# A change to a kernel

A Trainium2 kernel in raw Bass. Each change is traced through the code before it is run; then its result is given, and at the end why.

## The inputs

From the reference program:

~~~python
kernel_name = 'mk_xattn_seq_d4_seqx_r8_687a22'
~~~

The reference program's inputs, by name, type and shape:

~~~text
x: float32 [4, 256, 256]
ctx_2048: float32 [4, 64, 256]
mask_BxS2_ik0: int32 [4, 64]
mask_BxS2_bf1: bool [4, 64]
L0_xattn_q_w: float32 [256, 256]
L0_xattn_q_b: float32 [256]
L0_xattn_kv_w: float32 [256, 512]
L0_xattn_kv_b: float32 [512]
L0_xattn_out_w: float32 [256, 256]
L0_xattn_out_b: float32 [256]
L0_xattn_postnorm_w: float32 [256]
L0_xattn_mlp_w1: float32 [256, 1024]
L0_xattn_mlp_b1: float32 [1024]
L0_xattn_mlp_w2: float32 [1024, 256]
L0_xattn_mlp_b2: float32 [256]
L1_xattn_ln1_scale: float32 [256]
L1_xattn_ln1_offset: float32 [256]
L1_xattn_wq1: float32 [256, 2048]
L1_xattn_bq1: float32 [2048]
L1_xattn_wk1: float32 [256, 2048]
L1_xattn_bk1: float32 [2048]
L1_xattn_wv1: float32 [256, 2048]
L1_xattn_bv1: float32 [2048]
L1_xattn_wo1: float32 [2048, 256]
L1_xattn_bo1: float32 [256]
L1_xattn_bias_k1: float32 [1, 1, 16, 128]
L1_xattn_bias_v1: float32 [1, 1, 16, 128]
L1_xattn_ln2_scale: float32 [256]
L1_xattn_ln2_offset: float32 [256]
L1_xattn_wq2: float32 [256, 2048]
L1_xattn_bq2: float32 [2048]
L1_xattn_wk2: float32 [256, 2048]
L1_xattn_bk2: float32 [2048]
L1_xattn_wv2: float32 [256, 2048]
L1_xattn_bv2: float32 [2048]
L1_xattn_wo2: float32 [2048, 256]
L1_xattn_bo2: float32 [256]
L1_xattn_bias_k2: float32 [1, 1, 16, 128]
L1_xattn_bias_v2: float32 [1, 1, 16, 128]
L1_xattn_ln_mlp_scale: float32 [256]
L1_xattn_ln_mlp_offset: float32 [256]
L1_xattn_w_fc1: float32 [256, 1024]
L1_xattn_b_fc1: float32 [1024]
L1_xattn_w_fc2: float32 [1024, 256]
L1_xattn_b_fc2: float32 [256]
L2_xattn_ln1_w: float32 [256]
L2_xattn_ln1_b: float32 [256]
L2_xattn_q_w: float32 [256, 256]
L2_xattn_q_b: float32 [256]
L2_xattn_k_w: float32 [256, 256]
L2_xattn_k_b: float32 [256]
L2_xattn_v_w: float32 [256, 256]
L2_xattn_v_b: float32 [256]
L2_xattn_cproj_w: float32 [256, 256]
L2_xattn_cproj_b: float32 [256]
L2_xattn_ln2_w: float32 [256]
L2_xattn_ln2_b: float32 [256]
L2_xattn_fc_w: float32 [256, 1024]
L2_xattn_fc_b: float32 [1024]
L2_xattn_proj_w: float32 [1024, 256]
L2_xattn_proj_b: float32 [256]
L3_xattn_ln1_scale: float32 [256]
L3_xattn_ln1_offset: float32 [256]
L3_xattn_wq1: float32 [256, 2048]
L3_xattn_bq1: float32 [2048]
L3_xattn_wk1: float32 [256, 2048]
L3_xattn_bk1: float32 [2048]
L3_xattn_wv1: float32 [256, 2048]
L3_xattn_bv1: float32 [2048]
L3_xattn_wo1: float32 [2048, 256]
L3_xattn_bo1: float32 [256]
L3_xattn_bias_k1: float32 [1, 1, 16, 128]
L3_xattn_bias_v1: float32 [1, 1, 16, 128]
L3_xattn_ln2_scale: float32 [256]
L3_xattn_ln2_offset: float32 [256]
L3_xattn_wq2: float32 [256, 2048]
L3_xattn_bq2: float32 [2048]
L3_xattn_wk2: float32 [256, 2048]
L3_xattn_bk2: float32 [2048]
L3_xattn_wv2: float32 [256, 2048]
L3_xattn_bv2: float32 [2048]
L3_xattn_wo2: float32 [2048, 256]
L3_xattn_bo2: float32 [256]
L3_xattn_bias_k2: float32 [1, 1, 16, 128]
L3_xattn_bias_v2: float32 [1, 1, 16, 128]
L3_xattn_ln_mlp_scale: float32 [256]
L3_xattn_ln_mlp_offset: float32 [256]
L3_xattn_w_fc1: float32 [256, 1024]
L3_xattn_b_fc1: float32 [1024]
L3_xattn_w_fc2: float32 [1024, 256]
L3_xattn_b_fc2: float32 [256]
~~~

## The kernel

This version passes the check below. Parts that the changes do not touch are left out, as marked.

~~~python
import numpy as np
from contextlib import ExitStack
import concourse.bass as bass
from concourse import mybir
F32 = mybir.dt.float32
F32R = mybir.dt.float32r
I32 = mybir.dt.int32
U8 = mybir.dt.uint8
ACT = mybir.ActivationFunctionType
ALU = mybir.AluOpType
AX = mybir.AxisListType
P = 128
D = 256
DH = D // P
B = 4
S = 256
C = 64
TOK = B * S
TILES = TOK // P
H = 16
PAIRS = H // 2
HD = 16
HK = 128
# ... lines 24 to 26 left out
MASKED = -1.0e30
# ... lines 28 to 31 left out
ATTN = [("L1", 1), ("L1", 2), ("L3", 1), ("L3", 2)]
COLS = {}
def _col(name, n):
    COLS[name] = (sum(w for _, w in COLS.values()), n)
# ... lines 36 to 38 left out
for _l in ("L1", "L3"):
    _col(f"{_l}_ln_mlp_scale", DH)
    _col(f"{_l}_ln_mlp_offset", DH)
    _col(f"{_l}_b_fc1", FT)
_col("L0_q_b", DH)
_col("L0_k_b", DH)
_col("L0_v_b", DH)
_col("L0_postnorm_w", DH)
# ... lines 47 to 54 stand in the diff
_col("zero", DH)
NCOLS = sum(w for _, w in COLS.values())
ROWS = ["L0_out_b", "L0_mlp_b2", "L1_b_fc2", "L2_cproj_b", "L2_proj_b", "L3_b_fc2"]
UPDATES = [("L0", TILES), ("M0", B), ("T0", TILES), ("T1", TILES), ("M1", B),
           ("L2", TILES), ("M2", B), ("T2", TILES), ("T3", TILES), ("M3", B)]
def rows_before(phase):
    n = 0
    for name, k in UPDATES:
        if name == phase:
            return n
        n += k
    return n
# ... lines 67 to 73 left out
def build(nc, t):
    ctx = ExitStack()
    with ctx:
        def sb(name, shape, dt=F32):
            return ctx.enter_context(nc.sbuf_tensor(name, shape, dt))
        def sem(name):
            return ctx.enter_context(nc.semaphore(name))
        x = sb("x", [P, TILES, D])
        ctxT = sb("ctxT", [P, 2, DH, B * C])
        cols = sb("cols", [P, NCOLS])
# ... lines 84 to 97 stand in the diff
        arena_r = overlay("arena_r", [P, 16384], F32R)
        arena = sb("arena", [P, 16384])
        A = arena[:, 0:8192].rearrange("p (d g r s k) -> p d g r s k", d=DH, g=2, r=PAIRS, s=4)
        VW = arena[:, 8192:16384].rearrange("p (b r n) -> p b r n", b=B, r=PAIRS)
        oT0 = arena[:, 0:2 * 2 * DH * P].rearrange("p (k u d n) -> p k u d n", k=2, u=2, d=DH)
# ... lines 103 to 113 left out
        PN = H * C + H
        prob = sb("prob", [P, 2, PN])
        wq = sb("wq", [P, 2, 2, D], F32R)
# ... lines 117 to 123 stand in the diff
        kvd = sb("kvd", [P, 2, 4 * H])
        rho = sb("rho", [P, 2])
        vacc = sb("vacc", [P, D])
        crow = sb("crow", [P, D])
        bo = sb("bo", [1, 5, D])
# ... lines 129 to 135 stand in the diff
        w2L = overlay("w2L", [P, FT, D], F32R)
        w2 = sb("w2", [P, FT, D])
# ... lines 138 to 143 left out
        hT = sb("hT", [P, 2, DH, 2 * P])
        hH = sb("hH", [P, 2, DH, 2 * P], F32R)
        stat = sb("stat", [P, 2, 2, 6])
        mv = sb("mv", [P, 2, 2, 2])
# ... lines 148 to 153 stand in the diff
        early_slots = pT_all[:, :].rearrange("p (k n) -> p k n", k=4)
        def pT0(n):
# ... lines 156 to 158 left out
            if k == 4:
                return arena[:, 1024:1024 + VT0 * P]
            at = 2 * 4 * KEYS0 + (k - 5) * VT0 * P
            return late_slots[:, at:at + VT0 * P]
        mx = sb("mx", [P, 2, H])
        mx2 = sb("mx2", [P, 2, H])
# ... lines 165 to 172 stand in the diff
        hidH = arena_r[:, 5632:9728].rearrange("p (k f n) -> p k f n", k=2, f=FT)
        ps = ctx.enter_context(nc.psum_tensor("ps", [P, 8, 512], F32))
# ... lines 175 to 184 left out
        in_l2 = sem("in_l2")
        in_ring = [sem(f"in_ring{i}") for i in range(RING)]
        stored = sem("stored")
        pool_set = sem("pool_set")
        consts_ready = sem("consts_ready")
        mask_ready = sem("mask_ready")
        kvd_ready = sem("kvd_ready")
        xb_ready = sem("xb_ready")
        proj_ps = sem("proj_ps")
        proj_act = sem("proj_act")
        proj_dve = sem("proj_dve")
# ... lines 196 to 232 left out
        zT_ps = sem("zT_ps")
        h_ready = sem("h_ready")
# ... lines 235 to 240 stand in the diff
        p_half = sem("p_half")
        e_ready = sem("e_ready")
# ... lines 243 to 247 left out
        rows_done = sem("rows_done")
        kc_clear = sem("kc_clear")
        q_ps = sem("q_ps")
        q_ready = sem("q_ready")
        pv_ps = sem("pv_ps")
        oT_ready = sem("oT_ready")
# ... lines 254 to 267 left out
        def col(name, i=0, n=1):
            at = COLS[name][0] + i
            return cols[:, at:at + n]
        PASSES = ((0, 0), (0, 1), (1, 0))
# ... lines 272 to 286 stand in the diff
        def base0_out(t):
            bank = 7 - t if t < 4 else 7
            return ps[:, bank, 0:S] if t % 2 else ps[:, bank, 0:KEYS0]
        def v0_out(b, j):
# ... lines 291 to 296 stand in the diff
        def _(sp):
            sp.dma_start(w0, t["w0"]).then_inc(in_base, 16)
            sp.dma_start(kinT[:, :, 0, :], t["kinT"][:, :, 0, :]).then_inc(in_base, 16)
            sp.dma_start(cols[:, :], t["cols"]).then_inc(in_vec, 16)
            sp.dma_start(mask_i[:, :], t["mask_i"]).then_inc(in_vec, 16)
            sp.dma_start(mask_u[:, :], t["mask_u"]).then_inc(in_vec, 16)
            sp.dma_start(bo[:, :, :], t["bo"]).then_inc(in_vec, 16)
            sp.dma_start(arena[:, 10752:11264].rearrange("p (d n) -> p d n", d=DH), t["vw0"]).then_inc(in_vw0, 16)
            def load_mlp(l):
                if l > 0:
                    sp.wait_ge(rows_done, rows_before(f"M{l - 1}") + B)
                sp.dma_start(w1[:, :, :], t["w1"][l]).then_inc(in_w1, 16)
                sp.dma_start(w2[:, :, :], t["w2"][l]).then_inc(in_w2, 16)
            def load_keys(a):
# ... lines 311 to 313 left out
                for h in range(H):
# ... lines 315 to 318 left out
                    sp.dma_start(ring[:, n % RING, :], t["heads"][a, h]).then_inc(in_ring[n % RING], 16)
            def spread0(b, m):
# ... lines 321 to 338 left out
                for block, part in enumerate((0, 0, 1)):
                    for e in range(2):
                        at = 32 * block + 16 * e
# ... lines 342 to 367 left out
            sp.dma_start(wp2, t["wp2"]).then_inc(in_l2, 16)
            sp.dma_start(vw2, t["vw2"]).then_inc(in_l2, 16)
            sp.wait_ge(rows_done, rows_before("M1"))
            sp.dma_start(ctxD, t["ctxD"]).then_inc(in_l2, 16)
            load_mlp(2)
            sp.wait_ge(rows_done, rows_before("M2"))
# ... lines 374 to 376 left out
            for b in range(B):
                sp.wait_ge(rows_done, rows_before("M3") + b + 1)
# ... lines 379 to 381 left out
        def _(pool):
            g = nc.gpsimd
# ... lines 384 to 395 stand in the diff
            g.memset(sums_of[C:P, HD:2 * HD], 1.0).then_inc(pool_set, 1)
            pool.wait_ge(pool_set, 10)
            g.memset(neg_half[:, :], -0.5).then_inc(consts_ready, 1)
            pool.wait_ge(consts_ready, 1)
            def add_row(dst, n, name):
                g.tensor_tensor(dst[:, n, :], x[:, n, :], brow[:, ROWS.index(name), :], ALU.add).then_inc(xb_ready, 1)
            pool.wait_ge(in_vec, 64)
            def keys(a, heads):
                scale, shift = lnb[:, a % 2, 0, 0:D], lnb[:, a % 2, 1, 0:D]
                for h in heads:
                    n = a * H + h
                    k = n % 2
                    if h == 0:
                        pool.wait_ge(in_ln, 16 * (a + 1))
                        g.tensor_tensor(shift, shift, scale, ALU.subtract).then_inc(g_ready, 1)
# ... lines 411 to 413 left out
                    g.tensor_tensor(u[:, k, :], ring[:, n % RING, 512:768], scale, ALU.mult).then_inc(u_ready, 1)
# ... lines 415 to 419 left out
                    else:
                        pool.wait_ge(vacc_ready, n)
                        g.tensor_tensor(vacc[:, :], vacc[:, :], vpart[:, k, :], ALU.add).then_inc(vacc_ready, 1)
            def split_weights(l, j):
                c, high = j // 2, j % 2 == 0
                part = slice(c % 2 * 512, c % 2 * 512 + 512)
                two = slice(2 * (c - 4), 2 * (c - 4) + 2)
# ... lines 427 to 459 left out
            def tokens(a):
                for n in range(TILES):
# ... lines 462 to 467 left out
                    g.tensor_tensor(x[:, n, :], x[:, n, :], crow[:, :], ALU.add).then_inc(xb_ready, 1)
                    pool.wait_ge(rinv_ready, 8 * a + n + 1)
                    pm = prob[:, k, 0:HALF].rearrange("p (h c) -> p h c", c=C)
# ... lines 471 to 477 left out
            def mlp_rows(l, name):
                for b in range(B):
# ... lines 480 to 485 left out
                    for pair in range(FT // 2):
                        two = slice(2 * pair, 2 * pair + 2)
                        pool.wait_ge(hid_ready, (l * B + b) * FT + 2 * pair + 2)
                        g.tensor_tensor(hidL[:, (b + 1) % 2, two, :], hid[:, (b + 1) % 2, two, :], hidH[:, b % 2, two, :].bitcast(F32),
# ... lines 490 to 496 stand in the diff
            keys(0, range(2))
            power("T0", 2, 1)
# ... lines 499 to 530 left out
        @block.tensor
        def _(pe):
# ... lines 533 to 546 stand in the diff
                        mm(o[:, 0:D], ones[0:1, :], bo[:, 4, :], start=False, stop=True).then_inc(proj_ps, 1)
            def turn_m(l, b):
# ... lines 549 to 552 left out
                for d in range(DH):
                    for u in range(2):
                        at = d * 256 + u * P
# ... lines 556 to 576 left out
            def down(l, b):
# ... lines 578 to 582 left out
                for u in range(2):
                    at = slice(u * P, (u + 1) * P)
# ... lines 585 to 592 left out
            def attend0():
# ... lines 594 to 602 left out
                def values_of(b, j):
                    o = v0_out(b, j)
                    if j < 2:
                        for v in range(2):
                            for d in range(DH):
                                at = C * j + v * P
# ... lines 609 to 641 left out
                def values(n):
                    pe.wait_ge(pt0_ready, n + 4)
                    if n % 16 == 0:
                        pe.wait_ge(v0_ready, 3 * (n // 16) + 3)
                    if n % 8 == 0 and n > 0:
                        pe.wait_ge(o0_ready, n // 8)
                    for c in range(VT0):
                        for i in range(n, n + 4):
                            b, r, u = step0(i)
                            at = slice(32 * (r % 4), 32 * (r % 4) + 32)
                            last = mm(ps[at, 6, u * P:(u + 1) * P], V0[:, b, c, r, :], pT0(i)[:, c * P:(c + 1) * P],
                                      start=(c == 0), stop=(c == VT0 - 1))
                    last.then_inc(pv0_ps, 1)
                def output(g):
                    if g == 0:
                        pe.wait_ge(in_w0, 16 * 4)
                    pe.wait_ge(o0_ready, 2 * (g // 2 + 1))
                    bank = 6 if g == TILES - 2 else 7
                    for d in range(DH):
                        last = mm(ps[:, bank, 256:512], oT0[:, g // 2 % 2, g % 2, d, :], ow0[:, d, :],
                                  start=(d == 0), stop=(d == 1))
                    last.then_inc(o_ps, 1)
# ... lines 664 to 776 left out
            def tokens(a, seq):
# ... lines 778 to 809 left out
                def output(g):
                    n, k, b = base + g, g % 2, g // 2
                    pe.wait_ge(pT_act, n + 1)
                    if g == 0:
                        pe.wait_ge(crow_ready, a + 1)
                    else:
                        pe.wait_ge(rows_done, rows_before(f"T{a}") + g)
                    for c in range(PAIRS):
                        last = mm(ps[:, 6, 0:D], pT[:, k, c, :], VW[:, b, c, :], start=(c == 0), stop=(c == PAIRS - 1))
                    last.then_inc(o_ps, 1)
# ... lines 820 to 823 left out
                for i in range(1, TILES + 1):
# ... lines 825 to 828 left out
                    if i + 1 < TILES:
                        if a % 2 == 1 and i == TILES - 2:
                            pe.wait_ge(h_ready, base + TILES)
                            turn_m(a, 0)
                        scores(i + 1)
                    elif a % 2 == 1:
                        if i == TILES - 1:
                            turn_m(a, 1)
                            pe.wait_ge(s_used, base + TILES - 1)
                            up(a, 0, range(0, 4))
                        else:
                            pe.wait_ge(s_used, base + TILES)
                            up(a, 0, range(4, FT))
                    else:
                        if i == TILES - 1:
                            pe.wait_ge(s_used, base + TILES - 1)
                            heads_kv(a + 1, 0)
                        else:
                            turn_p(TILES - 1)
                            heads_kv(a + 1, 1)
# ... lines 849 to 877 stand in the diff
                    pe.wait_ge(e_ready, n + 1)
                    pe.wait_ge(pT_act, n)
                    for c in range(PAIRS):
                        last = nc.tensor.transpose(ps[:, 5 + c // 4, (c % 4) * P:(c % 4 + 1) * P],
                                                   prob[:, k, c * P:(c + 1) * P], ident[:, :])
                    last.then_inc(pT_ps, 1)
                def values(g):
                    n, k, b = base + g, g % 2, g // 2
# ... lines 886 to 940 stand in the diff
                    if i == 1 and l == 2:
                        up(l, i, range(0, 6))
                        pe.wait_ge(rows_done, rows_before(f"M{l}"))
                        up(l, i, range(6, FT))
                    elif i < B:
# ... lines 946 to 950 left out
                    if i == 1:
                        pe.wait_ge(rows_done, rows_before(f"M{l}"))
# ... lines 953 to 966 left out
            tokens(3, 4)
# ... lines 968 to 991 stand in the diff
            def base0(t):
                m, w = t // 2 % 2, t % 2
                b, at = t // 4, slice(KEYS0, KEYS0 + S) if w else slice(0, KEYS0)
# ... lines 995 to 999 left out
                a_(HL[:, m, 0, at], base0_out(t), ACT.Identity,
                   bias=qb0[:, m:m + 1] if w else col("L0_k_b", m)).then_inc(base_copied, 1)
# ... lines 1002 to 1011 left out
            def exp0(n):
# ... lines 1013 to 1017 left out
                for e in range(2):
                    last = a_(prob0[:, n % 4, e * KEYS0:(e + 1) * KEYS0], ps[:, 2 * (n % 2) + e, 0:KEYS0], ACT.Exp,
                              bias=nb[:, n % 2, e:e + 1], scale=-1.0, accum_out=sm[:, n % 2, e:e + 1])
                last.then_inc(p0_ready, 1)
            def values0(half):
# ... lines 1023 to 1026 left out
                a_(oT0[:, b % 2, :, d, :], ps[:, 6, 0:2 * P].rearrange("p (u n) -> p u n", u=2), ACT.Identity,
                   bias=col("L0_v_b", d)).then_inc(o0_ready, 1)
            MLP = (("L0_postnorm_w", "zero", "L0_mlp_b1", ACT.Gelu_apprx_tanh),
# ... lines 1030 to 1032 left out
            def turned_m(l, b):
                n, k = l * B + b, b % 2
                scale, offset, _, _ = MLP[l]
                act.wait_ge(zmT_ps, n + 1)
                for dst in (hT, hH):
                    for d in range(DH):
                        last = a_(dst[:, k, d, :], ps[:, turn_bank(l, b), d * 256:(d + 1) * 256], ACT.Identity,
                                  scale=col(scale, d), bias=col(offset, d))
                last.then_inc(hm_ready, 1)
            def gelus(l, b, fs):
                n = l * B + b
                _, _, bias, gelu = MLP[l]
# ... lines 1045 to 1078 left out
            def plus_one(n):
                at = 256 if n % TILES == 1 else 0
                act.wait_ge(zT_ps, n + (2 if n % TILES == 0 else 1))
                a_(hT[:, n % 2, :, 0:P], ps[:, 7, at:at + D].rearrange("p (d n) -> p d n", d=DH), ACT.Identity,
                   bias=ones[:, 0:1]).then_inc(h_ready, 1)
            def scaled(n, scale, offset, bank=7):
                k = n % 2
                act.wait_ge(zT_ps, n + 1)
                for d in range(DH):
                    last = a_(hT[:, k, d, 0:P], ps[:, bank, d * P:(d + 1) * P], ACT.Identity,
                              scale=col(scale, d), bias=col(offset, d))
                last.then_inc(h_ready, 1)
# ... lines 1091 to 1127 left out
            def tokens(a, seq):
                base = seq * TILES
                scale = float(HK) ** -0.5
# ... lines 1131 to 1137 left out
                for g in range(TILES):
                    n, k = base + g, g % 2
                    act.wait_ge(sub_half, 8 * a + g + 1)
                    a_(prob[:, k, 0:HALF], prob[:, k, 0:HALF], ACT.Exp, scale=-scale).then_inc(e_half, 1)
                    act.wait_ge(s_used, n + 1)
                    a_(prob[:, k, HALF:H * C], prob[:, k, HALF:H * C], ACT.Exp, scale=-scale)
                    act.wait_ge(mx2_ready, 8 * a + g + 1)
                    a_(prob[:, k, H * C:PN], mx2[:, k, :], ACT.Exp, scale=-scale).then_inc(e_ready, 1)
# ... lines 1146 to 1154 left out
                turned_p(TILES - 1)
                if a % 2 == 1:
# ... lines 1157 to 1183 stand in the diff
                        turned_m(2, 1)
                        gelus(2, 0, range(0, 4))
# ... lines 1186 to 1200 left out
        def _(dve):
            v = nc.vector
            steps = [0]
            def link(ins):
# ... lines 1205 to 1214 stand in the diff
            dve.wait_ge(in_vec, 64)
            v.tensor_scalar(qb0[:, :], col("L0_q_b", 0, DH), -1.0 / HD, None, ALU.mult).then_inc(w0_scaled, 1)
            at_k, at_bias = COLS["L1_bk1"][0], COLS["L1_bias_k1"][0]
# ... lines 1218 to 1226 stand in the diff
                dve.wait_ge(base_copied, t + 1)
                v.scalar_tensor_tensor(HL[:, m, 1, at], base0_out(t),
                                       qb0[:, m:m + 1] if w else col("L0_k_b", m), HL[:, m, 0, at].bitcast(F32),
                                       ALU.add, ALU.subtract).then_inc(hl_ready, 1)
            for t in range(4):
                split0(t)
            def max0(n):
# ... lines 1234 to 1237 left out
                v.tensor_reduce(nb[:, n % 2, :], ps[:, j:j + 2, 0:KEYS0], AX.X, ALU.min).then_inc(nb_ready, 1)
# ... lines 1239 to 1243 left out
            def invert0(n):
# ... lines 1245 to 1248 left out
                v.reciprocal(rinv[:, k, 0:2], sm[:, k, 0:2]).then_inc(rinv0_ready, 1)
            def rows0(g):
                dve.wait_ge(o_ps, g + 1)
                dve.wait_ge(xb_ready, g + 1)
                bank = 6 if g == TILES - 2 else 7
                v.tensor_tensor(x0[:, g, :], ps[:, bank, 256:512], x0[:, g, :], ALU.add).then_inc(rows_done, 1)
# ... lines 1255 to 1358 left out
                    tile_z("L2", 2 * TILES + g, g)
# ... lines 1360 to 1387 left out
            def tokens(a, seq):
                base = seq * TILES
                def softmax(g):
                    n, k = base + g, g % 2
                    main = [ps[:, SCORES[k][half], :].rearrange("p (h c) -> p h c", c=C) for half in range(2)]
                    pm = [prob[:, k, half * HALF:(half + 1) * HALF].rearrange("p (h c) -> p h c", c=C)
# ... lines 1394 to 1416 left out
                    v.reciprocal(rinv[:, k, :], sm[:, k, :]).then_inc(rinv_ready, 1)
                    dve.wait_ge(rinv_ready, 8 * a + g + 1)
                    v.tensor_tensor(pm[1], pm[1], of(rinv, 1), ALU.mult).then_inc(p_half, 1)
                def add(g):
                    dve.wait_ge(o_ps, TILES + base + g + 1)
                    dve.wait_ge(xb_ready, TILES * XB_AT[f"T{a}"] + g + 1)
                    v.tensor_tensor(x[:, g, :], ps[:, 6, 0:D], x[:, g, :], ALU.add).then_inc(rows_done, 1)
                for g in range(TILES):
# ... lines 1425 to 1428 left out
                    if a % 2 == 1 and g == TILES - 3:
                        dve.wait_ge(rows_done, rows_before(f"T{a}") + 2)
                        mlp_spread(a, 0)
                    elif a % 2 == 1 and g == TILES - 2:
                        mlp_z(a, 0)
                        dve.wait_ge(rows_done, rows_before(f"T{a}") + 4)
# ... lines 1435 to 1440 left out
                if a % 2 == 1:
                    add(TILES - 2)
                    add(TILES - 1)
                else:
                    first_tiles(a + 1, seq + 1, lambda: add(TILES - 2))
# ... lines 1446 to 1489 stand in the diff
                        tile_z("L2", base + i + 3, i + 3)
                    if i == TILES - 3:
                        dve.wait_ge(rows_done, rows_before("L2") + 2)
                        mlp_spread(2, 0)
                    elif i == TILES - 2:
                        mlp_z(2, 0)
                        dve.wait_ge(rows_done, rows_before("L2") + 4)
# ... lines 1497 to 1512 left out
            keys(3, 4)
            tokens(3, 4)
# ... lines 1515 to 1531 stand in the diff
    kvw = i["L0_kv_w"].reshape(D, D, 2)
    kvb = i["L0_kv_b"].reshape(D, 2)
    kin = np.concatenate([i["ctx_2048"], i["x"]], axis=1)
    kinT = _halves(np.ascontiguousarray(kin.reshape(B * KEYS0, D).T)).reshape(P, DH, B, KEYS0)
    cT = np.ascontiguousarray(i["ctx_2048"].reshape(B * C, D).T)
    cTs = np.ascontiguousarray(cT.reshape(D, 2, 2, C)[:, :, ::-1].reshape(D, B * C))
    cD = np.repeat(cT.reshape(D, B, 1, C), 2, axis=2).reshape(D, B * 2 * C)
    cols = np.zeros((P, NCOLS), f)
    for name, (at, n) in COLS.items():
        if name == "zero":
            continue
        if name == "L0_k_b":
# ... lines 1544 to 1553 stand in the diff
    brow = np.stack([i[r] for r in ROWS])
    heads = np.zeros((4, H, P, WIDTH), f)
    for a, (l, k) in enumerate(ATTN):
        wk = i[f"{l}_wk{k}"].reshape(DH, P, H, HK).transpose(2, 1, 0, 3).reshape(H, P, D)
        wv = i[f"{l}_wv{k}"].reshape(DH, P, H, HK).transpose(2, 1, 0, 3).reshape(H, P, D)
# ... lines 1559 to 1562 left out
    return {
        "ctxT": np.stack([_halves(cT), _halves(cTs)], axis=1),
        "ctxD": _halves(cD).reshape(P, DH, B, 2 * C),
        "kinT": kinT,
        "x": np.ascontiguousarray(i["x"].reshape(TILES, P, D).transpose(1, 0, 2)),
# ... lines 1568 to 1580 stand in the diff
        "lnb": np.stack([np.stack([i[f"{l}_ln{k}_scale"], i[f"{l}_ln{k}_offset"]]) for l, k in ATTN]),
        "heads": heads,
    }
def kernel(**inputs):
# ... lines 1585 to 1588 left out
    for name, a in _layout(inputs).items():
        a = np.ascontiguousarray(a)
# ... lines 1591 to 1596 stand in the diff
    t["out"] = [out[b].rearrange("(u p) n -> p u n", p=P) for b in range(B)]
    build(nc, t)
    r = run_bass_kernel_spmd(nc, [arrays], core_ids=[0])
    return r.results[0]["out_0_dram"]
~~~

## The check

Each version is built for the chip and then run in the instruction-level simulator with its race detector on. The run must end, and the outputs must be finite and agree with the reference within bounds. A version can fail by a data race, a semaphore race, a deadlock, NaN or inf, wrong values, a read of memory that it has not written, or a refusal by the build. The simulator fills memory that was never written with NaN and refuses most reads of bytes that still belong to an earlier tile. The race detector takes semaphore waits and drains, with what follows from them, as order. Queue order serves between TensorE's matmuls and transposes, except in the row-tile case below; on another engine it does not order a compute instruction's write after an earlier compute instruction's read, whatever the distance. It also counts as data races, when nothing orders them, two engines on one PSUM bank and 32-partition quadrant, reads included; two matmuls from different row tiles of one tiling mode into one bank and quadrant; and two Pool instructions in which different Q7 cores both read or both write the same 16 partitions, the cores being counted from each operand's start partition. A wait on an engine's compute instruction covers its earlier compute instructions. Most reads of SBUF or PSUM bytes last written under another tensor's name are refused, padding included.

## Change 1, to the kernel above

~~~diff
--- before.py
+++ after.py
@@ -47,8 +47,9 @@
 _col("L0_mlp_b1", FT)
 _col("L2_ln1_w", DH)
 _col("L2_ln1_b", DH)
-_col("L2_q_b", 4)
-_col("L2_k_b", 4)
+_col("L2_q_b", DH)
+_col("L2_k_b", 2 * DH)
+_col("L2_parity", 2)
 _col("L2_ln2_w", DH)
 _col("L2_ln2_b", DH)
 _col("L2_fc_b", FT)
@@ -84,14 +85,14 @@
         brow = sb("brow", [P, len(ROWS), D])
         ident = sb("ident", [P, P])
         ones = sb("ones", [P, P])
-        e16q = sb("e16q", [1, P])
+        ones_r = sb("ones_r", [P, P], F32R)
         sums_of = sb("sums_of", [P, 2 * HD])
         qb0 = sb("qb0", [P, DH])
         mask_i = sb("mask_i", [P, B * C], I32)
-        mask_u = sb("mask_u", [1, B * C], U8)
+        mask_u = sb("mask_u", [P, B * C], U8)
         mask_f = sb("mask_f", [P, B * C])
         mask0 = sb("mask0", [P, B * C], F32R)
-        mask2 = sb("mask2", [1, B * C])
+        mask2 = sb("mask2", [P, B * C], F32R)
         def overlay(name, shape, dt):
             with nc.sbuf_tensor(name, shape, dt) as tile:
                 return tile
@@ -117,7 +118,7 @@
         VT = sb("VT", [P, 2, B * C])
         u = sb("u", [P, 2, D])
         vpart = sb("vpart", [P, 2, D])
-        KC = arena[:, 9728:11776].rearrange("p (m b n) -> p m b n", m=4, b=B)
+        KC = arena[:, 9728:10752].rearrange("p (m b n) -> p m b n", m=DH, b=B)
         VC = arena[:, 11776:12800].rearrange("p (b r e c) -> p b r e c", b=B, r=PAIRS, e=2)
         ctxD = arena[:, 14912:15936].rearrange("p (d b n) -> p d b n", d=DH, b=B)
         lnb = sb("lnb", [P, 2, 2, D + 1])
@@ -129,7 +130,7 @@
         first_q = overlay("first_q", [P, 2 * 4 * 2 * S], F32R)
         Q0 = first_q[:, :].rearrange("p (m j e n) -> p m j e n", m=2, j=4, e=2)
         ring = sb("ring", [P, RING, WIDTH])
-        wp2 = ring[:, 0:2, 0:4 * D]
+        wp2 = ring[:, 0, 0:4 * D].rearrange("p (d n) -> p d n", d=DH)
         vw2 = ring[:, 2, 0:4 * D].rearrange("p (w d n) -> p w d n", w=2, d=DH)
         w1L = overlay("w1L", [P, DH, F], F32R)
         w1 = sb("w1", [P, DH, F])
@@ -148,6 +149,7 @@
         var = sb("var", [P, 2, 2])
         rstd = sb("rstd", [P, 2, 2])
         neg_half = sb("neg_half", [P, 2])
+        neg_one = sb("neg_one", [P, 1])
         sq = sb("sq", [P, D + 1])
         pT_all = sb("pT_all", [P, 4 * VT0 * P])
         pT = pT_all[:, 0:2 * 8 * P].rearrange("p (k c n) -> p k c n", k=2, c=8)
@@ -165,8 +167,8 @@
         sm = sb("sm", [P, 2, H])
         rinv = sb("rinv", [P, 2, H])
         nb = sb("nb", [P, 2, 2])
-        qT2 = arena[:, 4096:5120].rearrange("p (k m n) -> p k m n", k=2, m=4)
-        inv2 = arena[:, 5120:5376]
+        qT2 = arena[:, 4096:4608].rearrange("p (k m n) -> p k m n", k=2, m=DH)
+        inv2 = arena[:, 4608:5120].rearrange("p (k n) -> p k n", k=2)
         oT = sb("oT", [P, 2, DH, P])
         hid = arena[:, 0:4096].rearrange("p (k f n) -> p k f n", k=2, f=FT)
         hidL = arena_r[:, 0:4096].rearrange("p (k f n) -> p k f n", k=2, f=FT)
@@ -235,6 +237,7 @@
         s_ps = sem("s_ps")
         s_used = sem("s_used")
         s_half = sem("s_half")
+        s2_half = sem("s2_half")
         mx2_ready = sem("mx2_ready")
         sub_half = sem("sub_half")
         e_half = sem("e_half")
@@ -272,15 +275,15 @@
         HALF = H // 2 * C
         def up_slot(l, b, f):
             if b == 0 and l > 0:
-                bank, half = (((0, 4, 5, 6) if l == 2 else (0, 1, 2, 5))[f // 2], f % 2)
+                bank, half = ((0, 1, 2, 5)[f // 2], f % 2)
             else:
                 bank, half = f // 2, f % 2
             return ps[:, bank, half * 256:(half + 1) * 256]
-        TURN_M = ((7, 7), (7, 7), (4, 7), (7, 7))
+        TURN_M = ((7, 7), (7, 7), (7, 7), (7, 7))
         SCORES = ((0, 1), (2, 5))
         def turn_bank(l, b):
             return TURN_M[l][b] if b < 2 else 4
-        JOBS = [("kc", m) for m in range(4)] + [("vc", b) for b in range(B)]
+        JOBS = [("kc", m) for m in range(DH)] + [("vc", b) for b in range(B)]
         NJ = len(JOBS)
         def step0(n):
             return n // 16, 4 * (n // 8 % 2) + n % 4, n // 4 % 2
@@ -291,6 +294,8 @@
             if j < 2:
                 return ps[:, 7 if b else 3, 256 * j:256 * j + 256]
             return ps[:, 7 if b else 2, 0:P]
+        def out2(g):
+            return ps[:, 7 if g < 4 else 3, D:2 * D]
         block = ctx.enter_context(nc.Block())
         SEQ = (0, 1, 3, 4)
         @block.sync
@@ -384,12 +389,12 @@
             g.memset(ones[:, :], 1.0).then_inc(pool_set, 1)
             g.memset(V0, 0.0).then_inc(pool_set, 1)
             g.memset(ident[:, :], 0.0).then_inc(pool_set, 1)
-            g.memset(e16q[:, :], 0.0).then_inc(pool_set, 1)
+            g.memset(neg_one[:, :], -1.0).then_inc(pool_set, 1)
             g.memset(sums_of[:, :], 0.0).then_inc(pool_set, 1)
             pool.wait_ge(pool_set, 5)
             g.affine_select(out=ident[:, :], in_=ident[:, :], compare_op=ALU.not_equal, fill=1.0,
                             base=0, pattern=[[-1, P]], channel_multiplier=1).then_inc(pool_set, 1)
-            g.memset(e16q[:, :].rearrange("p (q r) -> p q r", q=4)[:, :, HD:HD + 1], 1.0).then_inc(pool_set, 1)
+            g.tensor_copy(ones_r[:, :], ones[:, :]).then_inc(pool_set, 1)
             g.memset(lnb[:, :, 1, D:D + 1], 1.0).then_inc(pool_set, 1)
             g.memset(sums_of[0:C, 0:HD], 1.0).then_inc(pool_set, 1)
             pool.wait_ge(pool_set, 9)
@@ -490,7 +495,7 @@
                                         ALU.subtract).then_inc(hidL_ready, 1)
                     if l == 1 and b == 1:
                         pool.wait_ge(rows_done, rows_before("M1"))
-                        g.memset(arena[:, 9728:12800], 0.0).then_inc(kc_clear, 1)
+                        g.memset(arena[:, 11776:12800], 0.0).then_inc(kc_clear, 1)
             pool.wait_ge(xb_ready, TILES)
             mlp_rows(0, "L0_mlp_b2")
             first_norms(0)
@@ -533,14 +538,14 @@
             mm = nc.tensor.matmul
             def project():
                 for n, (kind, i) in enumerate(JOBS):
-                    if n == 7:
-                        pe.wait_ge(proj_act, 1)
-                    o = ps[:, n % 7, :]
+                    if n == NJ - 1:
+                        pe.wait_ge(rows_done, rows_before("L2"))
+                    o = ps[:, n, :]
                     if kind == "kc":
                         for d in range(DH):
-                            mm(o[:, 0:B * C], wp2[:, d, 512 + i * P:512 + (i + 1) * P], ctxT[:, 0, d, :],
-                               start=(d == 0), stop=False)
-                        mm(o[:, 0:B * C], e16q[:, :], mask2[:, :], start=False, stop=True).then_inc(proj_ps, 1)
+                            last = mm(o[:, 0:B * C], wp2[:, d, D + i * P:D + (i + 1) * P], ctxT[:, 0, d, :],
+                                      start=(d == 0), stop=(d == 1))
+                        last.then_inc(proj_ps, 1)
                     else:
                         for d in range(DH):
                             mm(o[:, 0:D], ctxD[:, d, i, :], vw2[:, 0, d, :], start=(d == 0), stop=False)
@@ -849,29 +854,29 @@
                     output(i - 1)
             def attend2(seq):
                 base = seq * TILES
-                pe.wait_ge(rows_done, rows_before("L2"))
-                pe.wait_ge(in_l2, 48)
-                project()
-                pe.wait_ge(proj_act, NJ // 2)
-                pe.wait_ge(proj_dve, NJ // 2)
                 def queries(g):
                     pe.wait_ge(h_ready, base + g + 1)
                     if g >= 1:
-                        pe.wait_ge(q_ready, g)
-                    for m in range(4):
+                        pe.wait_ge(s2_half, g)
+                    for m in range(DH):
                         for d in range(DH):
-                            last = mm(ps[:, 4, m * P:(m + 1) * P], wp2[:, d, m * P:(m + 1) * P], hT[:, g % 2, d, 0:P],
-                                      start=(d == 0), stop=(d == 1))
+                            last = mm(ps[:, 0, D + m * P:D + (m + 1) * P], wp2[:, d, m * P:(m + 1) * P],
+                                      hT[:, g % 2, d, 0:P], start=(d == 0), stop=(d == 1))
                     last.then_inc(q_ps, 1)
                 def scores(g):
                     k, b = g % 2, g // 2
                     pe.wait_ge(q_ready, g + 1)
                     if g >= 1:
                         pe.wait_ge(s_used, base + g)
-                    for m in range(4):
-                        for s in range(2):
-                            at = slice(C * s, C * s + C)
-                            last = mm(ps[:, s, m * P:(m + 1) * P], qT2[at, k, m, :], KC[at, m, b, :], start=True, stop=True)
+                    for j in range(4):
+                        at = slice(32 * j, 32 * j + 1)
+                        mm(ps[:, j, 0:D], ones_r[at, :], mask2[at, b * C:(b + 1) * C].unsqueeze(1).broadcast_to([1, 4, C]),
+                           start=True, stop=False)
+                    for m in range(DH):
+                        for j in range(4):
+                            at = slice(32 * j, 32 * j + 32)
+                            last = mm(ps[:, j, m * P:(m + 1) * P], qT2[at, k, m, :], KC[at, m, b, :],
+                                      start=False, stop=(m == 1))
                     last.then_inc(s_ps, 1)
                 def turn_p(g):
                     n, k = base + g, g % 2
@@ -886,55 +891,66 @@
                     pe.wait_ge(pT_act, n + 1)
                     if g >= 1:
                         pe.wait_ge(oT_ready, g)
-                    for s in range(2):
+                    for m in range(DH):
                         for w in range(2):
-                            for m in range(4):
-                                c = 4 * s + m
-                                at = slice(32 * m, 32 * m + 32)
-                                what = VC[:, b, c, :, :].rearrange("p e c -> p (e c)") if w == 0 else sums_of[:, :]
-                                last = mm(ps[at, 2, w * D + s * P:w * D + (s + 1) * P], what, pT[:, k, c, :],
+                            for j in range(4):
+                                at = slice(32 * j, 32 * j + 32)
+                                what = VC[:, b, 4 * m + j, :, :].rearrange("p e c -> p (e c)") if w == 0 else sums_of[:, :]
+                                last = mm(ps[at, 4, w * D + m * P:w * D + (m + 1) * P], what, pT[:, k, 2 * j + m, :],
                                           start=True, stop=True)
                     last.then_inc(pv_ps, 1)
                 def output(g):
                     pe.wait_ge(oT_ready, g + 1)
                     if g >= 1:
                         pe.wait_ge(rows_done, rows_before("L2") + g)
+                    if g < 4:
+                        pe.wait_ge(h_ready, base + g + 6 if g < 3 else base + TILES)
+                    else:
+                        pe.wait_ge(s_used, base + TILES)
                     for d in range(DH):
-                        last = mm(ps[:, 3, 0:D], oT[:, g % 2, d, :], vw2[:, 1, d, :], start=(d == 0), stop=(d == 1))
+                        last = mm(out2(g), oT[:, g % 2, d, :], vw2[:, 1, d, :], start=(d == 0), stop=(d == 1))
                     last.then_inc(o_ps, 1)
                 def turn_z2(g):
                     if g >= 1:
                         pe.wait_ge(h_ready, base + g)
+                    if g >= 6:
+                        pe.wait_ge(rows_done, rows_before("L2") + g - 5)
                     pe.wait_ge(z_ready, base + g + 1)
                     for d in range(DH):
                         last = nc.tensor.transpose(ps[:, 7, d * P:(d + 1) * P],
                                                    z[:, g % 2, 0, d * P:(d + 1) * P], ident[:, :])
                     last.then_inc(zT_ps, 1)
                 turn_z2(0)
+                pe.wait_ge(in_l2, 48)
+                project()
+                pe.wait_ge(proj_act, 1)
+                queries(0)
                 turn_z2(1)
-                queries(0)
-                for i in range(TILES + 2):
+                pe.wait_ge(proj_act, NJ // 2)
+                pe.wait_ge(proj_dve, NJ // 2)
+                for i in range(TILES + 3):
                     if i < TILES:
                         scores(i)
                     if 1 <= i <= TILES:
                         turn_p(i - 1)
-                    if i + 1 < TILES:
-                        queries(i + 1)
-                    if 2 <= i <= TILES:
-                        output(i - 2)
                     if i + 2 < TILES:
                         turn_z2(i + 2)
                     if i == TILES - 1:
+                        pe.wait_ge(rows_done, rows_before("L2") + 4)
                         turn_m(2, 0)
                     elif i == TILES:
                         turn_m(2, 1)
+                    if 2 <= i <= TILES + 1:
+                        values(i - 2)
+                    if i + 1 < TILES:
+                        queries(i + 1)
+                    if i == TILES:
                         pe.wait_ge(s_used, base + TILES)
                         up(2, 0, range(0, 4))
-                    if 1 <= i <= TILES:
-                        values(i - 1)
-                    if i == TILES + 1:
+                    elif i == TILES + 1:
                         up(2, 0, range(4, FT))
-                        output(TILES - 1)
+                    if i >= 3:
+                        output(i - 3)
             def mlp(l):
                 base = l * B
                 for i in range(1, B + 1):
@@ -968,24 +984,22 @@
             mlp(3)
         def job_out(eng, copy, n):
             kind, i = JOBS[n]
-            o = ps[:, n % 7, :]
+            o = ps[:, n, :]
             if kind == "kc":
-                c = COLS["L2_k_b"][0] + i
-                for j in range(4):
-                    at = slice(32 * j, 32 * j + 32)
-                    last = copy(KC[at, i, :, j % 2 * C:(j % 2 + 1) * C], o[at, 0:B * C].rearrange("p (b n) -> p b n", b=B),
-                                cols[at, c:c + 1])
+                for e in range(2):
+                    last = copy(KC[:, i, :, e * C:(e + 1) * C], o[:, 0:B * C].rearrange("p (b n) -> p b n", b=B),
+                                col("L2_parity", e), col("L2_k_b", 2 * e + i))
                 return last
             ov = o[:, 0:D].rearrange("p (r e c) -> p r e c", r=PAIRS, e=2)
-            copy(VC[0:C, i, :, 0, 0:HD], ov[0:C, :, 0, :], None)
-            return copy(VC[C:P, i, :, 1, 0:HD], ov[C:P, :, 1, :], None)
+            copy(VC[0:C, i, :, 0, 0:HD], ov[0:C, :, 0, :], None, None)
+            return copy(VC[C:P, i, :, 1, 0:HD], ov[C:P, :, 1, :], None, None)
         @block.scalar
         def _(act):
             a_ = nc.scalar.activation
-            def copy(out, in_, bias):
+            def copy(out, in_, scale, bias):
                 if bias is None:
                     return a_(out, in_, ACT.Copy)
-                return a_(out, in_, ACT.Identity, bias=bias)
+                return a_(out, in_, ACT.Identity, scale=scale, bias=bias)
             act.wait_ge(pool_set, 1)
             a_(mx2[:, 0, 0:1], ones[:, 0:1], ACT.Exp)
             act.wait_ge(in_vec, 64)
@@ -1157,27 +1171,27 @@
                     gelus(a, 0, range(4, FT))
             def attend2(seq):
                 base = seq * TILES
+                scaled(base, "L2_ln1_w", "L2_ln1_b")
                 act.wait_ge(kc_clear, 1)
                 for n in range(0, NJ, 2):
                     act.wait_ge(proj_ps, n + 1)
                     job_out(act, copy, n).then_inc(proj_act, 1)
-                scaled(base, "L2_ln1_w", "L2_ln1_b")
                 scaled(base + 1, "L2_ln1_w", "L2_ln1_b")
-                for i in range(TILES + 1):
-                    if i >= 1:
+                for i in range(TILES + 2):
+                    if 1 <= i <= TILES:
                         n, k = base + i - 1, (i - 1) % 2
                         act.wait_ge(pT_ps, n + 1)
                         for half in range(2):
                             last = a_(pT[:, k, 4 * half:4 * half + 4, :],
                                       ps[:, 5 + half, :].rearrange("p (c n) -> p c n", c=4), ACT.Copy)
                         last.then_inc(pT_act, 1)
+                    if i + 2 < TILES:
+                        scaled(base + i + 2, "L2_ln1_w", "L2_ln1_b")
                     if i < TILES:
                         n, k = base + i, i % 2
                         act.wait_ge(s_used, n + 1)
                         a_(prob[:, k, 0:H * C], prob[:, k, 0:H * C], ACT.Exp, scale=float(HD) ** -0.5)\
                             .then_inc(e_ready, 1)
-                    if i + 2 < TILES:
-                        scaled(base + i + 2, "L2_ln1_w", "L2_ln1_b")
                     if i == TILES - 1:
                         turned_m(2, 0)
                     elif i == TILES:
@@ -1205,10 +1219,10 @@
                 steps[0] += 1
                 ins.then_inc(dve_step, 1)
                 dve.wait_ge(dve_step, steps[0])
-            def copy(out, in_, bias):
+            def copy(out, in_, scale, bias):
                 if bias is None:
                     return v.tensor_copy(out, in_)
-                return v.tensor_scalar(out, in_, bias, None, ALU.add)
+                return v.tensor_scalar(out, in_, scale, bias, ALU.mult, ALU.add)
             v.memset(Q0[0:96, :, :, :, :].bitcast(F32), 0.0).then_inc(q0_set, 1)
             dve.wait_ge(in_base, 32)
             v.tensor_scalar(w0[:, 1, :, :], w0[:, 1, :, :], -1.0 / HD, None, ALU.mult).then_inc(w0_scaled, 1)
@@ -1218,9 +1232,9 @@
             v.tensor_tensor(kvd[:, :, :].rearrange("p w n -> p (w n)"), cols[:, at_k:at_k + 8 * H],
                             cols[:, at_bias:at_bias + 8 * H], ALU.subtract).then_inc(kvd_ready, 1)
             link(v.tensor_copy(mask_f[:, :], mask_i[:, :]))
-            v.tensor_scalar(mask0[:, :], mask_f[:, :], 0.0, -MASKED, ALU.is_equal, ALU.mult)
-            link(v.tensor_copy(mask2[:, :], mask_u[:, :]))
-            v.tensor_scalar(mask2[:, :], mask2[:, :], 0.0, MASKED, ALU.is_equal, ALU.mult).then_inc(mask_ready, 1)
+            link(v.tensor_scalar(mask0[:, :], mask_f[:, :], 0.0, -MASKED, ALU.is_equal, ALU.mult))
+            link(v.tensor_copy(mask_f[:, :], mask_u[:, :]))
+            v.tensor_scalar(mask2[:, :], mask_f[:, :], 0.0, MASKED, ALU.is_equal, ALU.mult).then_inc(mask_ready, 1)
             def split0(t):
                 m, w = t // 2 % 2, t % 2
                 at = slice(KEYS0, KEYS0 + S) if w else slice(0, KEYS0)
@@ -1446,44 +1460,45 @@
                     add(TILES - 1)
             def attend2(seq):
                 base = seq * TILES
-                dve.wait_ge(rows_done, rows_before("L2"))
                 dve.wait_ge(kc_clear, 1)
                 for n in range(1, NJ, 2):
                     dve.wait_ge(proj_ps, n + 1)
                     job_out(dve, copy, n).then_inc(proj_dve, 1)
                 def queries(g):
                     dve.wait_ge(q_ps, g + 1)
-                    v.tensor_tensor(qT2[:, g % 2, :, :], ps[:, 4, :].rearrange("p (m n) -> p m n", m=4),
-                                    col("L2_q_b", 0, 4).unsqueeze(2).broadcast_to([P, 4, P]), ALU.add)\
+                    v.tensor_tensor(qT2[:, g % 2, :, :], ps[:, 0, D:2 * D].rearrange("p (m n) -> p m n", m=DH),
+                                    col("L2_q_b", 0, DH).unsqueeze(2).broadcast_to([P, DH, P]), ALU.add)\
                         .then_inc(q_ready, 1)
                 def values(g):
                     dve.wait_ge(pv_ps, g + 1)
-                    link(v.reciprocal(inv2, ps[:, 2, D:2 * D]))
-                    v.tensor_tensor(oT[:, g % 2, :, :], ps[:, 2, 0:D].rearrange("p (d n) -> p d n", d=DH),
-                                    inv2.rearrange("p (d n) -> p d n", d=DH), ALU.mult).then_inc(oT_ready, 1)
+                    link(v.reciprocal(inv2[:, g % 2, :], ps[:, 4, D:2 * D]))
+                    v.tensor_tensor(oT[:, g % 2, :, :], ps[:, 4, 0:D].rearrange("p (d n) -> p d n", d=DH),
+                                    inv2[:, g % 2, :].rearrange("p (d n) -> p d n", d=DH), ALU.mult).then_inc(oT_ready, 1)
                 tile_z("L2", base + 2, 2)
                 queries(0)
-                for i in range(TILES + 2):
-                    if i >= 2:
-                        values(i - 2)
+                for i in range(TILES + 3):
                     if i < TILES:
                         k = i % 2
                         dve.wait_ge(s_ps, base + i + 1)
-                        main = ps[:, 0:2, :].rearrange("p s (m c) -> p s m c", c=C)
-                        mj = mx[:, k, :].rearrange("p (s m) -> p s m", s=2)
-                        pm = prob[:, k, 0:H * C].rearrange("p (s m c) -> p s m c", s=2, c=C)
-                        link(v.tensor_reduce(mj, main, AX.X, ALU.max))
-                        v.tensor_tensor(pm, main, mj.unsqueeze(3).broadcast_to([P, 2, H // 2, C]), ALU.subtract)\
-                            .then_inc(s_used, 1)
+                        for half in range(2):
+                            two = slice(2 * half, 2 * half + 2)
+                            main = ps[:, two, 0:D].rearrange("p j (m c) -> p j m c", c=C)
+                            mj = mx[:, k, :].rearrange("p (j m) -> p j m", j=4)[:, two]
+                            pm = prob[:, k, 0:H * C].rearrange("p (j m c) -> p j m c", j=4, c=C)[:, two]
+                            link(v.tensor_reduce(mj, main, AX.X, ALU.max))
+                            v.tensor_tensor(pm, main, mj.unsqueeze(3).broadcast_to([P, 2, 4, C]), ALU.subtract)\
+                                .then_inc(s2_half if half == 0 else s_used, 1)
                     if i == TILES:
                         mlp_split(2, 0)
+                    if i >= 3:
+                        values(i - 3)
                     if i + 1 < TILES:
                         queries(i + 1)
-                    if i >= 2:
-                        g = i - 2
+                    if i >= 3:
+                        g = i - 3
                         dve.wait_ge(o_ps, TILES + base + g + 1)
                         dve.wait_ge(xb_ready, TILES * XB_AT["L2"] + g + 1)
-                        v.tensor_tensor(x[:, g, :], ps[:, 3, 0:D], x[:, g, :], ALU.add).then_inc(rows_done, 1)
+                        v.tensor_tensor(x[:, g, :], out2(g), x[:, g, :], ALU.add).then_inc(rows_done, 1)
                     if i + 4 < TILES:
                         tile_spread(i + 4)
                     if i + 3 < TILES:
@@ -1515,17 +1530,11 @@
             mlp(3)
 def _halves(w):
     return np.ascontiguousarray(np.asarray(w).reshape(-1, P, w.shape[-1]).transpose(1, 0, 2))
-def _padded(w):
-    out = np.zeros((w.shape[0], H, 32), w.dtype)
-    out[:, :, :HD] = w.reshape(w.shape[0], H, HD)
-    return out.reshape(w.shape[0], H * 32)
-def _padded_bias(v, row16):
-    out = np.zeros((H, 32), v.dtype)
-    out[:, :HD] = v.reshape(H, HD)
-    out[:, HD] = row16
-    return out.reshape(4, P).T
-def _by_strip(v):
-    return v.reshape(4, 2, 2, HD, *v.shape[1:]).transpose(1, 0, 2, *range(3, 3 + v.ndim)).reshape(v.shape)
+def _of_parity(v):
+    out = np.zeros((2, H, HD), v.dtype)
+    for e in range(2):
+        out[e, e::2] = v.reshape(H, HD)[e::2]
+    return out.reshape(2 * DH, P).T
 def _layout(i):
     i = {k.replace("_xattn_", "_"): np.asarray(v) for k, v in i.items()}
     f = np.float32
@@ -1544,10 +1553,10 @@
             v = kvb[:, 0].reshape(n, P).T
         elif name == "L0_v_b":
             v = kvb[:, 1].reshape(n, P).T
-        elif name == "L2_q_b":
-            v = _padded_bias(i[name], 1.0)
         elif name == "L2_k_b":
-            v = _padded_bias(i[name], 0.0)
+            v = _of_parity(i[name])
+        elif name == "L2_parity":
+            v = _of_parity(np.ones(D, f))[:, ::DH]
         else:
             v = i[name].reshape(n, P).T
         cols[:, at:at + n] = v
@@ -1568,13 +1577,12 @@
         "cols": cols,
         "mask_i": i["mask_BxS2_ik0"].reshape(1, B * C),
         "mask_u": np.ascontiguousarray(i["mask_BxS2_bf1"]).view(np.uint8).reshape(1, B * C),
-        "bo": np.stack([i[f"{l}_bo{k}"] for l, k in ATTN] + [_by_strip(i["L2_v_b"])])[None],
+        "bo": np.stack([i[f"{l}_bo{k}"] for l, k in ATTN] + [i["L2_v_b"]])[None],
         "w0": np.stack([_halves(np.ascontiguousarray(kvw[:, :, 0])), _halves(i["L0_q_w"])], axis=1),
         "vw0": _halves(np.ascontiguousarray(kvw[:, :, 1])),
         "ow0": _halves(i["L0_out_w"]),
-        "wp2": _halves(np.concatenate([_padded(i["L2_q_w"]), _padded(i["L2_k_w"])], axis=1)),
-        "vw2": np.stack([_halves(np.ascontiguousarray(_by_strip(np.ascontiguousarray(i["L2_v_w"].T)).T)),
-                         _halves(_by_strip(i["L2_cproj_w"]))], axis=1),
+        "wp2": _halves(np.concatenate([i["L2_q_w"], i["L2_k_w"]], axis=1)),
+        "vw2": np.stack([_halves(i["L2_v_w"]), _halves(i["L2_cproj_w"])], axis=1),
         "brow": brow,
         "w1": np.stack([_halves(i[k]) for k in ("L0_mlp_w1", "L1_w_fc1", "L2_fc_w", "L3_w_fc1")]),
         "w2": np.stack([_halves(i[k]) for k in ("L0_mlp_w2", "L1_w_fc2", "L2_proj_w", "L3_w_fc2")]),
@@ -1591,6 +1599,7 @@
         arrays[f"in_{name}_dram"] = a
         t[name] = nc.dram_tensor(f"in_{name}_dram", a.shape, mybir.dt.from_np(a.dtype), kind="ExternalInput").ap()
     t["mask_i"] = t["mask_i"].broadcast_to([P, B * C])
+    t["mask_u"] = t["mask_u"].broadcast_to([P, B * C])
     t["brow"] = t["brow"].unsqueeze(0).broadcast_to([P, len(ROWS), D])
     t["lnb"] = [t["lnb"][a].unsqueeze(0).broadcast_to([P, 2, D]) for a in range(4)]
     out = nc.dram_tensor("out_0_dram", (B, S, D), F32, kind="ExternalOutput").ap()
~~~

### Trace

1. The hunks in order.
- Columns: `L2_q_b` becomes 2 wide, `L2_k_b` 4, and `L2_parity` is new, 2 wide.
- Buffers: `e16q` goes and `ones_r` [128,128] F32R arrives. `mask_u` and `mask2` take 128 partitions, and `mask2` becomes F32R. `KC` is arena 9728:10752, `wp2` is ring slot 0, `qT2` is 4096:4608, `inv2` is 4608:5120 in two slots, `neg_one` is new.
- `s2_half` is new. `up_slot` and `TURN_M` lose their L2 exceptions. `JOBS` has 2+4=6 entries. `out2(g)` is the high half of bank 7 or 3.
- Pool: two preamble instructions replaced, shorter arena memset.
- PE: `project` on banks 0-5; `queries` in the high half of bank 0; `scores` as four row tiles into banks 0-3; `values` in bank 4; a reordered loop of TILES+3=11 trips.
- `job_out`, ACT loop, DVE masks and DVE loop follow. The host layout uses natural head order.

2. Layout. Do the indices still meet? `qT2` half m holds heads 8m..8m+7, so strip j holds heads 8m+2j+e. `KC[:, i, :, e*C:(e+1)*C]` is K times the parity column plus the parity bias, so the other head's 16 rows are 0. Score column m*128+e*64+c of bank j is head 8m+2j+e. In `prob` it falls in chunk 2j+m, which `values` reads as `pT[:, k, 2 * j + m, :]` with `VC[:, b, 4 * m + j]`, the pair 8m+2j, 8m+2j+1. Output rows 32j+16e of half m are in natural order, as `L2_cproj_w` now is. `_of_parity` reshaped to (4,128).T gives column 2e+half, and `[:, ::DH]` gives columns 0 and 2. These agree.

3. Masks. `mask0` reads `mask_f` under `link`, the `mask_u` copy overwrites it under `link`, then `mask2` is written. All three edges have waits. `mask2` has -1e30 where the mask is 0, and the seed writes it before scores accumulate. Rows 0, 32, 64, 96 exist, since `t["mask_u"]` is broadcast to P. Whether left-out lines read `mask_f` later cannot be seen.

4. Pool count. Five memsets reach 5; affine, copy, lnb and one sums_of memset reach 9; the last reaches 10. `ones_r` copies `ones` after `pool_set` 5. PE reads `ones_r` only after `proj_act`, which follows `kc_clear`, a later Pool instruction. `neg_one` is written and has no printed reader, which is harmless. Space: 512 bytes leave with `e16q`, 512 arrive, and `neg_one` is tiny.

5. Seed matmul legality. Stationary [1,128] and moving [1,4,64] are both F32R, with start partition 32j, a row tile position the Trainium skill allows on its TensorE page (0/32/64/96). Row tile j writes only bank j in both seed and main, so two row tiles never share a bank. The seed's start clears the bank's bits; the m matmuls add over 0:128 and 128:256. Whether the builder minds a 3-D moving pattern against a 2-D output is not shown; both count 256.

6. Early project. The removed `rows_before("L2")` waits raise the question whether banks 0-5 or the arena are still in use by MLP 1. Banks 0-3 held `up` output; `down(1,3)` consumes every hidden tile, so those reads are over. Bank 4 held the turned tiles for b≥2, needed before `up`. Bank 5 is guarded by `if n == NJ - 1` waiting for L2. The bank of `down` is left out; the guard fits 5 or 6, and bank 6 is first used after it. `KC` lies in the range the old memset cleared after the same M1 wait, beyond `hidH`'s end 9728. DVE's last job waits `proj_ps` 6, so it inherits the L2 wait. No wait loops: the final M1 additions depend on PE only through earlier PE work.

7. First trip. `scaled(base)` raises `h_ready`; ACT job 0 raises `proj_act` 1 and frees bank 0; `queries(0)` writes its high half. `turn_z2(1)` follows, then 3 and 3 are awaited, matching three jobs each. `scores(0)` needs `q_ready` 1. Later `queries(g)` needs `s2_half` g, so DVE has left banks 0 and 1, and DVE's second half uses banks 2 and 3. `scores(i+1)` waits `q_ready` and `s_used`. Bank 0 closes.

8. Bank 7 shared by `turn_z2` and `out2`. At i=3 `turn_z2(5)` is issued, then `output(0)` waits `h_ready` base+6, the ACT read of tile 5. At i=4 `turn_z2(6)` waits one row done, which DVE adds at its i=3. At i=5 `turn_z2(7)` waits two rows and `output(2)` waits base+8. At i=6 `output(3)` waits base+8. At i=7 four rows are awaited before `turn_m(2, 0)`. ACT and DVE never read bank 7 together.

9. Does that cycle? PE i=4 needs DVE row 0, which follows `values(0)`, `queries(4)` and `o_ps` 1, all fed by PE i=3. `turn_z2(5)` needs z tile 5, made at DVE i=2. `values(1)` on PE i=3 needs `oT_ready` 1, given by DVE i=3 after `scores(3)`. ACT at i=3 does pT 2, scaled 5, exp 3, matching PE order. No circle.

10. Buffer reuse. `pT` slot n is rewritten after `turn_p(n)` at PE i=n+1; `values(n-2)` ran at i=n. `prob` is rewritten after `scores(i)`, behind `turn_p(i-2)`. `mx` reuse is ordered through `s_used`, then `scores`. `oT` slot g waits `pv_ps` g+1, after `output(g-2)`. `inv2` reuse is ordered by `oT_ready` through `values` on PE. hT slot reuse waits `zT_ps`, after the queries that read it.

11. Tail. `output(4)` at i=7 uses bank 3 after `s_used` base+8. `up(2, 0, 0..3)` at i=8 uses banks 0 and 1 after the same count. At i=9 `values(7)` waits `pT_act`, then `up` takes banks 2 and 5. `output(7)` at i=10 waits `oT_ready` 8, freeing bank 4 for the next turn. `up(l, i, range(6, FT))` waits M2 before bank 3. `mlp_split(2, 0)` at DVE i=8 needs `turned_m(2, 0)`, ACT i=7, fed by PE i=7.

12. DVE's lag grew from two tiles to three. At i=5 the wait is 2 with three rows added; at i=6 it is 4 with exactly four added. Later waits in the left-out lines cannot be tested: a wait for six rows at i=7 would stop DVE, as only five exist there.

13. Nothing printed fails. The riskiest access is bank 7 shared by transposes and output, closed by `pe.wait_ge(h_ready, base + g + 6 if g < 3 else base + TILES)` with `rows_before("L2") + g - 5`. The residual doubt is left-out waits and the bank of `down`. The forecast is a pass.

Verdict before the run: it passes the check (chance of passing: 75 in 100).

### Result

The version passed the check.

## Why change 1 passed

A near version failed with a data race:

~~~text
PsumBankConflict: PSUM bank conflict (core 0): PE WRITE(ps) and the earlier Activation READ(ps) both use PSUM bank 0, partitions 0-31, and nothing orders them: the earlier instruction is Activation instruction #589 and engine PE is only synchronized with Activation instructions through #587.
Prior Instruction I-8400 : ACT Activation out=[dt.float32@arena_set+9792:[[16384, 128], [128, 4], [1, 64]]] in=[dt.float32@ps_set:[[4096, 128], [1, 256]], dt.float32@cols_set+304:[[322, 128], [1, 1]], dt.float32@cols_set+307:[[322, 128], [1, 1]], 0] func=ActivationFunctionType.Identity  update:S[proj_act]++1
[cut]
~~~

From that version to this one:

~~~diff
--- before.py
+++ after.py
@@ -877,5 +877,5 @@
                             at = slice(32 * j, 32 * j + 32)
                             last = mm(ps[:, j, m * P:(m + 1) * P], qT2[at, k, m, :], KC[at, m, b, :],
-                                      start=False, stop=True)
+                                      start=False, stop=(m == 1))
                     last.then_inc(s_ps, 1)
                 def turn_p(g):
@@ -924,4 +924,5 @@
                 pe.wait_ge(in_l2, 48)
                 project()
+                pe.wait_ge(proj_act, 1)
                 queries(0)
                 turn_z2(1)
~~~

`queries(0)` and the first projection job share bank 0. `project` puts job 0 in `ps[:, 0, :]`; ACT's `job_out` reads columns 0 to 255 of it twice, once per `e`. `queries(0)` writes columns 256 to 511, `ps[:, 0, D + m * P:D + (m + 1) * P]`. Different columns do not help: the check counts two engines on one bank and quadrant, and the Trainium skill's PSUM page says disjoint columns of one bank × quadrant still collide.

`pe.wait_ge(proj_act, 1)` before `queries(0)` keeps this right, because ACT attaches the increment to the second of job 0's two reads. The near version lacked it. Its message names I-8400, which writes arena at 9792, that is 9728 + 64 and so `e` = 1 of job 0, and carries `update:S[proj_act]++1`. PE was synchronized with ACT only through #587 and the read is #589; the wait on `h_ready`, raised before job 0, fits that. The message does not name the PE write, but between job 0's matmuls and `pe.wait_ge(proj_act, NJ // 2)` only `queries(0)` writes bank 0 on PE.

For later trips, `pe.wait_ge(s2_half, g)` puts `queries(g)` after DVE's reads of banks 0 and 1. The other differing line, the `stop` flag, is not needed to explain this message; its effect alone is not run.

On a chip. No chip run of this version is shown, and a pass in the simulator leaves that open.

The trace in hindsight. Step 7 closed the place where the near version broke: "`proj_act` 1 and frees bank 0". Step 13 ranked bank 7 as riskiest; its waits also hold as recounted in step 8. Step 9 is wrong in one detail: it says DVE's `values(0)` is fed by PE i=3, but PE issues `values(0)` at i=2, since the loop calls `values(i - 2)`; its conclusion stands. 

The pass settles for the check the doubts left open: later readers of `mask_f` (step 3), the 3-D moving pattern (step 5), the bank of `down` (step 6) and the left-out row waits after DVE's i=6 (step 12). Steps 6 and 12 rested partly on left-out lines.

To carry over. When a change puts a new matmul output in the free half of a PSUM bank, check that PE waits for the other engine's last read of that bank's other half, not only for the matmul's own operands.
